# Shorter start and tail of the graph-layer pipeline: loads split over two queues, start-up products in idle PSUM banks, reordered prologue, early first block of the next graph, last graph's normalisation and store split

A Trainium2 kernel in raw Bass, reviewed for correctness before it was run.

## The reference

~~~python
import numpy as np
import jax
import jax.numpy as jnp
def _softmax(x, axis=-1):
    return jax.nn.softmax(x, axis=axis)
def _gelu(x):
    return jax.nn.gelu(x, approximate=True)
def _silu(x):
    return jax.nn.silu(x)
def _sigmoid(x):
    return jax.nn.sigmoid(x)
def _layernorm(x, axis=-1, eps=1e-05):
    m = jnp.mean(x, axis=axis, keepdims=True)
    v = jnp.var(x, axis=axis, keepdims=True)
    return (x - m) / jnp.sqrt(v + eps)
def _scatter_add(tgt, idx, src, axis=0):
    return tgt.at[idx].add(src)
def _segment_sum(src, seg, n):
    return jax.ops.segment_sum(src, seg, n)
kernel_name = 'mk_adj_resnorm_d1_adj_r2_3b1262'
def setup_inputs(seed: int=0):
    np.random.seed(seed)
    _w = jnp.asarray
    def _rec_inputs():
        import jax
        import jax.numpy as jnp
        _gk = jax.random.key(seed)
        x = -0.0002928 + 1 * jax.random.normal(jax.random.fold_in(_gk, 1), (16, 512, 256), jnp.float32)
        _w = (1.0 + jnp.arange(512, dtype=jnp.float32)) ** (-0.5)
        _w = _w / _w.mean()
        _pij = jnp.clip(0.015625 * _w[:, None] * _w[None, :], 0.0, 1.0)
        _a = jax.random.uniform(jax.random.fold_in(_gk, 2), (16, 512, 512)) < _pij
        _a = jnp.logical_or(_a, jnp.swapaxes(_a, -1, -2))
        _a = jnp.logical_or(_a, jnp.eye(512, dtype=bool))
        _af = _a.astype(jnp.float32)
        _af = _af * jax.random.uniform(jax.random.fold_in(_gk, 3), (16, 512, 512), jnp.float32, 0.05, 1)
        adj = _af
        return (x, adj)
    x, adj = _rec_inputs()
    def _L0_gnn_setup():
        import jax, jax.numpy as jnp
        import numpy as np
        B, N, DIN, DOUT, K = (4, 1024, 256, 256, 3)
        key = jax.random.key(seed)
        ks = jax.random.split(key, 8)
        X = jax.random.normal(ks[0], (B, N, DIN), dtype=jnp.float32)
        A = jax.random.uniform(ks[1], (B, N, N), dtype=jnp.float32)
        Wv = jax.random.normal(ks[2], (DIN, DOUT), dtype=jnp.float32) * 0.02
        bv = jax.random.normal(ks[3], (DOUT,), dtype=jnp.float32) * 0.02
        aw = jax.random.normal(ks[4], (2 * DOUT, 1), dtype=jnp.float32) * 0.05
        ab = jax.random.normal(ks[5], (1,), dtype=jnp.float32) * 0.05
        Wk = jax.random.normal(ks[6], (K, DIN, DOUT), dtype=jnp.float32) * 0.02
        bk = jax.random.normal(ks[7], (K, DOUT), dtype=jnp.float32) * 0.02
        return {'X': X, 'A': A, 'Wv': Wv, 'bv': bv, 'aw': aw, 'ab': ab, 'Wk': Wk, 'bk': bk}
    _L0_gnn_all = _L0_gnn_setup()
    _L0_gnn_in = {k: v for k, v in _L0_gnn_all.items() if k in ('Wv', 'bv', 'aw', 'ab', 'Wk', 'bk')}
    del _L0_gnn_all
    return {'x': x, 'adj': adj, 'L0_gnn_Wv': _L0_gnn_in['Wv'], 'L0_gnn_bv': _L0_gnn_in['bv'], 'L0_gnn_aw': _L0_gnn_in['aw'], 'L0_gnn_ab': _L0_gnn_in['ab'], 'L0_gnn_Wk': _L0_gnn_in['Wk'], 'L0_gnn_bk': _L0_gnn_in['bk']}
def reference(x, adj, L0_gnn_Wv, L0_gnn_bv, L0_gnn_aw, L0_gnn_ab, L0_gnn_Wk, L0_gnn_bk):
    import jax
    import jax.numpy as jnp
    def _L0_gnn_ref(X, A, Wv, bv, aw, ab, Wk, bk):
        import jax, jax.numpy as jnp
        import numpy as np
        B, N, DIN, DOUT, K = (4, 1024, 256, 256, 3)
        d = Wv.shape[1]
        Xw = X @ Wv + bv
        sj = Xw @ aw[:d, 0]
        si = Xw @ aw[d:, 0]
        e = jax.nn.leaky_relu(sj[:, None, :] + si[:, :, None] + ab[0], negative_slope=0.2)
        alpha_matrix = A * jnp.exp(e)
        transition = alpha_matrix / (jnp.sum(alpha_matrix, axis=-1, keepdims=True) + 1e-12)
        H = jnp.zeros(X.shape[:-1] + (d,), dtype=X.dtype)
        Xk = X
        for k in range(Wk.shape[0]):
            H = H + Xk @ Wk[k] + bk[k]
            Xk = jnp.einsum('bij,bjd->bid', transition, Xk)
        return jax.nn.relu(H)
    x = _layernorm(x + _L0_gnn_ref(x, adj, L0_gnn_Wv, L0_gnn_bv, L0_gnn_aw, L0_gnn_ab, L0_gnn_Wk, L0_gnn_bk), axis=-1)
    return x
_drawn_inputs = setup_inputs
def setup_inputs(seed=0):
    import zlib
    import numpy as np
    out = dict(_drawn_inputs(seed))
    spreads = {}
    factors = {'L0_gnn_Wv': 4.355, 'L0_gnn_bv': 23.591, 'L0_gnn_aw': 4.428}
    for name, (base, spread) in spreads.items():
        noise = np.random.default_rng([zlib.crc32(name.encode()), seed]).standard_normal(out[name].shape)
        drawn = base * np.exp(spread * noise) if base else spread * noise
        out[name] = jnp.asarray(drawn.astype(out[name].dtype))
    for name, factor in factors.items():
        out[name] = (out[name] * factor).astype(out[name].dtype)
    return out
~~~

## The kernel before

This version passed the check below.

~~~python
from contextlib import ExitStack
import concourse.bass as bass
from concourse import mybir
ALU = mybir.AluOpType
ACT = mybir.ActivationFunctionType
F32 = mybir.dt.float32
F32R = mybir.dt.float32r
P = 128
ROWSUM_EPS = 1e-12
LN_EPS = 1e-5
PAR = 2
def build(nc, xT, adjT, x, Wv, bv, aw, ab, Wk, bk, out):
    G, N, D = x.shape
    NB = N // P
    KB = D // P
    STEPS = Wk.shape[0]
    assert NB == 4 and KB == 2 and STEPS == 3 and G % 2 == 0
    WA = 2 * D
    WB = D + 2
    SJ, SI = D, D + 1
    U1 = D + 2
    PAIR = NB // 2
    xT_of = xT.rearrange("(q u) p k n -> q u p k n", u=PAR)
    adjT_of = adjT.rearrange("(q u) p b n -> q u p b n", u=PAR)
    x_of = x.rearrange("(q u) (p b) d -> q u p (b d)", u=PAR, b=NB)
    out_of = out.rearrange("(q u) (p b) d -> q u p (b d)", u=PAR, b=NB)
    def done(g4, n):
        return g4 + n
    with ExitStack() as ctx:
        def sb(name, shape, dt=F32):
            return ctx.enter_context(nc.sbuf_tensor(name, shape, dt))
        def ps(name, shape):
            return ctx.enter_context(nc.psum_tensor(name, shape, F32))
        def sem(name):
            return ctx.enter_context(nc.semaphore(name))
        w_raw = sb("w_raw", [P, KB, WA + WB])
        w_hi = sb("w_hi", [P, KB, WA + WB], F32R)
        w_lo = sb("w_lo", [P, KB, WA + WB], F32R)
        wv = sb("wv", [P, KB, D])
        aw_row = sb("aw_row", [P, 2, D])
        bv_row = sb("bv_row", [P, D])
        bk_row = sb("bk_row", [P, STEPS, D])
        ab_col = sb("ab_col", [P, 1])
        aw_sum = sb("aw_sum", [P, D])
        b01_row = sb("b01_row", [P, D])
        product = sb("product", [P, 5, D])
        c_col = sb("c_col", [P, 1])
        bias_row = sb("bias_row", [P, WB])
        ident = sb("ident", [P, P])
        xT_in = [sb(f"xT_in{u}", [P, KB, N]) for u in range(PAR)]
        adj_in = [sb(f"adj_in{u}", [P, NB, N]) for u in range(PAR)]
        x_in = [sb(f"x_in{u}", [P, NB, D]) for u in range(PAR)]
        xT_hi = [sb(f"xT_hi{u}", [P, KB, N], F32R) for u in range(PAR)]
        xT_lo = [sb(f"xT_lo{u}", [P, KB, N], F32R) for u in range(PAR)]
        g0s = [sb(f"g0s{u}", [P, NB, WB]) for u in range(PAR)]
        g1 = [sb(f"g1_{u}", [P, NB, D]) for u in range(PAR)]
        factors = [sb(f"factors{u}", [P, NB, 2]) for u in range(PAR)]
        g2_hi = [sb(f"g2_hi{u}", [P, NB, U1], F32R) for u in range(PAR)]
        g2_lo = [sb(f"g2_lo{u}", [P, NB, U1], F32R) for u in range(PAR)]
        alpha = sb("alpha", [P, NB, N])
        al_hi = [sb(f"al_hi{u}", [P, NB, N], F32R) for u in range(PAR)]
        al_lo = [sb(f"al_lo{u}", [P, NB, N], F32R) for u in range(PAR)]
        denom = sb("denom", [P, NB])
        rcp = [sb(f"rcp{u}", [P, NB]) for u in range(PAR)]
        rcp_f = sb("rcp_f", [P, NB])
        v = sb("v", [P, NB, D])
        v_hi = sb("v_hi", [P, NB, D], F32R)
        v_lo = sb("v_lo", [P, NB, D], F32R)
        h = sb("h", [P, NB, D])
        y = [sb(f"y{u}", [P, NB, D]) for u in range(PAR)]
        y_sum = sb("y_sum", [P, NB])
        dev_sum = sb("dev_sum", [P, NB])
        minus_half = sb("minus_half", [P, PAIR])
        var_eps = sb("var_eps", [P, NB])
        minus_mean = sb("minus_mean", [P, NB])
        rstd = sb("rstd", [P, NB])
        shift = sb("shift", [P, NB])
        res = [sb(f"res{u}", [P, NB, D]) for u in range(PAR)]
        ps_a = ps("ps_a", [P, 2, WA])
        ps_b = ps("ps_b", [P, 512])
        ps_z = ps("ps_z", [P, N])
        ps_u = ps("ps_u", [P, NB, 512])
        w_loaded = sem("w_loaded")
        small_loaded = sem("small_loaded")
        xT_loaded = [sem(f"xT_loaded{u}") for u in range(PAR)]
        adj_loaded = [sem(f"adj_loaded{u}") for u in range(PAR)]
        x_loaded = [sem(f"x_loaded{u}") for u in range(PAR)]
        stored = [sem(f"stored{u}") for u in range(PAR)]
        zeroed = sem("zeroed")
        ident_ready = sem("ident_ready")
        setup = sem("setup")
        w_hi_ready = sem("w_hi_ready")
        w_ready = sem("w_ready")
        xh_ready = sem("xh_ready")
        x_split = sem("x_split")
        wa_done = sem("wa_done")
        wb_done = sem("wb_done")
        g1_ready = sem("g1_ready")
        g2_ready = sem("g2_ready")
        g0s_ready = sem("g0s_ready")
        z_done = sem("z_done")
        factors_done = sem("factors_done")
        fh_ready = sem("fh_ready")
        f_ready = sem("f_ready")
        rcpf_done = sem("rcpf_done")
        exp_done = sem("exp_done")
        alpha_done = sem("alpha_done")
        alh_ready = sem("alh_ready")
        al_ready = sem("al_ready")
        t1_done = sem("t1_done")
        denom_done = sem("denom_done")
        rcp_done = sem("rcp_done")
        v_done = sem("v_done")
        vh_ready = sem("vh_ready")
        v_ready = sem("v_ready")
        t2_done = sem("t2_done")
        h_done = sem("h_done")
        y_done = sem("y_done")
        mean_done = sem("mean_done")
        dev_done = sem("dev_done")
        eps_done = sem("eps_done")
        rstd_done = sem("rstd_done")
        norm_ready = sem("norm_ready")
        res_ready = sem("res_ready")
        SMALL = 16 * 5
        block = ctx.enter_context(nc.Block())
        LOOPED = 4 * (G - 2)
        @block.sync
        def _(sp):
            def load_xT(q, u, first=False):
                if not first:
                    sp.wait_ge(x_split, done(8 * q + 4 * u, -4))
                sp.dma_start(xT_in[u][:, :, :], xT_of[q, u]).then_inc(xT_loaded[u], 16)
            def load_adj(q, u, first=False):
                if not first:
                    sp.wait_ge(alpha_done, done(8 * q + 4 * u, -4))
                sp.dma_start(adj_in[u][:, :, :], adjT_of[q, u]).then_inc(adj_loaded[u], 16)
            def load_x(q, u, first=False):
                if not first:
                    sp.wait_ge(y_done, done(8 * q + 4 * u, -4))
                sp.dma_start(x_in[u][:, :, :].rearrange("p b d -> p (b d)"), x_of[q, u]).then_inc(x_loaded[u], 16)
            sp.dma_start(wv[:, :, :], Wv.rearrange("(k p) n -> p k n", p=P)).then_inc(small_loaded, 16)
            sp.dma_start(aw_row[:, :, :].rearrange("p a d -> p (a d)"),
                         aw.rearrange("n a -> a n").partition_broadcast(P)).then_inc(small_loaded, 16)
            load_xT(0, 0, first=True)
            sp.dma_start(w_raw[:, :, WA:WA + D], Wk[0].rearrange("(k p) n -> p k n", p=P)).then_inc(w_loaded, 16)
            sp.dma_start(bv_row[:, :], bv.partition_broadcast(P)).then_inc(small_loaded, 16)
            sp.dma_start(ab_col[:, :], ab.partition_broadcast(P)).then_inc(small_loaded, 16)
            sp.dma_start(bk_row[:, :, :], bk.partition_broadcast(P)).then_inc(small_loaded, 16)
            for k in range(1, STEPS):
                sp.dma_start(w_raw[:, :, (k - 1) * D:k * D], Wk[k].rearrange("(k p) n -> p k n", p=P))\
                    .then_inc(w_loaded, 16)
            load_adj(0, 0, first=True)
            load_xT(0, 1, first=True)
            load_adj(0, 1, first=True)
            for u in range(PAR):
                load_xT(1, u)
                load_adj(1, u)
                load_x(0, u, first=True)
            with sp.Fori(2, G // PAR, 1) as q:
                for u in range(PAR):
                    load_xT(q, u)
                    load_adj(q, u)
                    load_x(q - 1, u)
            for u in range(PAR):
                load_x(G // PAR - 1, u)
        @block.gpsimd
        def _(pool):
            nc.gpsimd.memset(ident[:, :], 0.0).then_inc(zeroed, 1)
            pool.wait_ge(zeroed, 1)
            nc.gpsimd.affine_select(out=ident[:, :], in_=ident[:, :], compare_op=ALU.not_equal, fill=1.0, base=0,
                                    pattern=[[-1, P]], channel_multiplier=1).then_inc(ident_ready, 1)
            nc.gpsimd.memset(minus_half[:, :], -0.5).then_inc(zeroed, 1)
            pool.wait_ge(zeroed, 2)
            def norm(g4, half):
                rows = slice(2 * half, 2 * half + 2)
                n = done(g4, 2 * half + 2)
                pool.wait_ge(y_done, n)
                nc.gpsimd.tensor_scalar(minus_mean[:, rows], y_sum[:, rows], -1.0 / D, None, ALU.mult)\
                    .then_inc(mean_done, 2)
                pool.wait_ge(dev_done, n)
                nc.gpsimd.tensor_scalar(var_eps[:, rows], dev_sum[:, rows], 1.0 / D, LN_EPS, ALU.mult, ALU.add)\
                    .then_inc(eps_done, 2)
                if half == 0 and (not isinstance(g4, int) or g4 > 0):
                    pool.wait_ge(res_ready, g4)
                pool.wait_ge(eps_done, n)
                nc.gpsimd.tensor_tensor(rstd[:, rows], var_eps[:, rows], minus_half[:, :], ALU.pow)\
                    .then_inc(rstd_done, 2)
                pool.wait_ge(mean_done, n)
                pool.wait_ge(rstd_done, n)
                nc.gpsimd.tensor_tensor(shift[:, rows], minus_mean[:, rows], rstd[:, rows], ALU.mult)\
                    .then_inc(norm_ready, 2)
            norm(0, 0)
            norm(0, 1)
            with pool.Fori(4, 4 * G, 4) as g4:
                norm(g4, 0)
                norm(g4, 1)
        @block.tensor
        def _(pe):
            def products_a(g4, u):
                pe.wait_ge(x_split, done(g4, 4))
                for b in range(NB):
                    if b >= 2 or not isinstance(g4, int) or g4 >= 4:
                        pe.wait_ge(g2_ready, done(g4, b - 1))
                    rows = slice(b * P, (b + 1) * P)
                    for k in range(KB):
                        bank = ps_a[:, b % 2, :]
                        nc.tensor.matmul(bank, xT_hi[u][:, k, rows], w_hi[:, k, 0:WA], start=k == 0, stop=False)
                        nc.tensor.matmul(bank, xT_hi[u][:, k, rows], w_lo[:, k, 0:WA], start=False, stop=False)
                        last = nc.tensor.matmul(bank, xT_lo[u][:, k, rows], w_hi[:, k, 0:WA], start=False,
                                                stop=k == KB - 1)
                    last.then_inc(wa_done, 1)
            def products_b(g4, u, b):
                if b == 0:
                    pe.wait_ge(x_split, done(g4, 4))
                if not isinstance(g4, int) or g4 + b > 0:
                    pe.wait_ge(g0s_ready, done(g4, b))
                rows = slice(b * P, (b + 1) * P)
                for k in range(KB):
                    bank = ps_b[:, 0:WB]
                    cols = slice(WA, WA + WB)
                    nc.tensor.matmul(bank, xT_hi[u][:, k, rows], w_hi[:, k, cols], start=k == 0, stop=False)
                    nc.tensor.matmul(bank, xT_hi[u][:, k, rows], w_lo[:, k, cols], start=False, stop=False)
                    last = nc.tensor.matmul(bank, xT_lo[u][:, k, rows], w_hi[:, k, cols], start=False,
                                            stop=k == KB - 1)
                last.then_inc(wb_done, 1)
            def spread_si(g4, u):
                pe.wait_ge(g0s_ready, done(g4, 4))
                if not isinstance(g4, int) or g4 > 0:
                    pe.wait_ge(exp_done, g4)
                for b in range(NB):
                    last = nc.tensor.transpose(ps_z[:, b * P:(b + 1) * P],
                                               g0s[u][:, b, SI:SI + 1].to_broadcast([P, P]), ident[:, :])
                last.then_inc(z_done, 4)
            def apply_1(g4, u, b):
                if b == 0:
                    pe.wait_ge(al_ready, done(g4, 4))
                    pe.wait_ge(g2_ready, done(g4, 4))
                    pe.wait_ge(f_ready, done(g4, 4))
                if not isinstance(g4, int) or g4 > 0:
                    pe.wait_ge(h_done, done(g4, b - 3))
                cols = slice(b * P, (b + 1) * P)
                for j in range(NB):
                    nc.tensor.matmul(ps_u[:, b, 0:U1], al_hi[u][:, j, cols], g2_hi[u][:, j, :], start=j == 0,
                                     stop=False)
                    nc.tensor.matmul(ps_u[:, b, 0:U1], al_hi[u][:, j, cols], g2_lo[u][:, j, :], start=False,
                                     stop=False)
                    last = nc.tensor.matmul(ps_u[:, b, 0:U1], al_lo[u][:, j, cols], g2_hi[u][:, j, :], start=False,
                                            stop=j == NB - 1)
                last.then_inc(t1_done, 1)
            def apply_2(g4, u, b):
                if b == 0:
                    pe.wait_ge(v_ready, done(g4, 4))
                cols = slice(b * P, (b + 1) * P)
                for j in range(NB):
                    nc.tensor.matmul(ps_u[:, b, 0:D], al_hi[u][:, j, cols], v_hi[:, j, :], start=j == 0, stop=False)
                    nc.tensor.matmul(ps_u[:, b, 0:D], al_hi[u][:, j, cols], v_lo[:, j, :], start=False, stop=False)
                    last = nc.tensor.matmul(ps_u[:, b, 0:D], al_lo[u][:, j, cols], v_hi[:, j, :], start=False,
                                            stop=j == NB - 1)
                last.then_inc(t2_done, 1)
            pe.wait_ge(w_ready, 1)
            for b in range(NB):
                products_b(0, 0, b)
            pe.wait_ge(ident_ready, 1)
            spread_si(0, 0)
            pe.wait_ge(w_ready, 2)
            products_a(0, 0)
            for b in range(NB):
                products_b(4, 1, b)
            spread_si(4, 1)
            for b in range(NB):
                apply_1(0, 0, b)
            with pe.Fori(0, LOOPED, 8) as pair4:
                for u in range(PAR):
                    g4 = pair4 + 4 * u
                    products_a(g4 + 4, 1 - u)
                    for b in range(NB):
                        apply_2(g4, u, b)
                        products_b(g4 + 8, u, b)
                    apply_1(g4 + 4, 1 - u, 0)
                    spread_si(g4 + 8, u)
                    for b in range(1, NB):
                        apply_1(g4 + 4, 1 - u, b)
            products_a(LOOPED + 4, 1)
            for b in range(NB):
                apply_2(LOOPED, 0, b)
            for b in range(NB):
                apply_1(LOOPED + 4, 1, b)
            for b in range(NB):
                apply_2(LOOPED + 4, 1, b)
        @block.scalar
        def _(act):
            def split_x(g4, u, loads):
                act.wait_ge(xT_loaded[u], loads)
                if not isinstance(g4, int) or g4 >= 8:
                    act.wait_ge(wa_done, done(g4, -4))
                nc.scalar.activation(xT_hi[u][:, :, :], xT_in[u][:, :, :], ACT.Copy).then_inc(xh_ready, 4)
            def leave_a(g4, u, b):
                act.wait_ge(wa_done, done(g4, b + 1))
                if b == 0 and (not isinstance(g4, int) or g4 >= 8):
                    act.wait_ge(t1_done, done(g4, -4))
                    act.wait_ge(v_done, done(g4, -4))
                f = factors[u][:, b, 0:1]
                nc.scalar.activation(g2_hi[u][:, b, 0:D], ps_a[:, b % 2, D:WA], ACT.Copy, scale=f)
                nc.scalar.activation(g1[u][:, b, :], ps_a[:, b % 2, 0:D], ACT.Copy, scale=f).then_inc(g1_ready, 1)
            def factor(g4, u):
                act.wait_ge(g0s_ready, done(g4, 4))
                if not isinstance(g4, int) or g4 >= 8:
                    act.wait_ge(v_done, done(g4, -4))
                nc.scalar.activation(factors[u][:, :, :], g0s[u][:, :, D:WB], ACT.Exp, scale=0.25)\
                    .then_inc(factors_done, 4)
                act.wait_ge(factors_done, done(g4, 4))
                nc.scalar.activation(g2_hi[u][:, :, D:U1], factors[u][:, :, :], ACT.Copy).then_inc(fh_ready, 4)
            def exponential(g4, u, b):
                if b == 0:
                    act.wait_ge(z_done, done(g4, 4))
                    if not isinstance(g4, int) or g4 > 0:
                        act.wait_ge(al_ready, g4)
                nc.scalar.activation(alpha[:, b, :], ps_z[:, :], ACT.Exp, scale=-1.0, bias=g0s[u][:, b, SJ:SJ + 1])\
                    .then_inc(exp_done, 1)
            def alpha_high(g4, u, half):
                act.wait_ge(alpha_done, done(g4, 2 * half + 2))
                if half == 0 and (not isinstance(g4, int) or g4 >= 8):
                    act.wait_ge(t2_done, done(g4, -4))
                rows = slice(2 * half, 2 * half + 2)
                nc.scalar.activation(al_hi[u][:, rows, :], alpha[:, rows, :], ACT.Copy).then_inc(alh_ready, 2)
            def v_high(g4, half):
                act.wait_ge(v_done, done(g4, 2 * half + 2))
                if half == 0 and (not isinstance(g4, int) or g4 > 0):
                    act.wait_ge(t2_done, g4)
                rows = slice(2 * half, 2 * half + 2)
                nc.scalar.activation(v_hi[:, rows, :], v[:, rows, :], ACT.Copy).then_inc(vh_ready, 2)
            def deviations(g4, u, half, stores=0):
                act.wait_ge(mean_done, done(g4, 2 * half + 2))
                if half == 0 and (not isinstance(g4, int) or g4 >= 8):
                    act.wait_ge(stored[u], stores)
                for b in range(2 * half, 2 * half + 2):
                    nc.scalar.activation(res[u][:, b, :], y[u][:, b, :], ACT.Square, bias=minus_mean[:, b:b + 1],
                                         accum_out=dev_sum[:, b:b + 1]).then_inc(dev_done, 1)
            def normalise(g4, u, half):
                act.wait_ge(norm_ready, done(g4, 2 * half + 2))
                for b in range(2 * half, 2 * half + 2):
                    nc.scalar.activation(res[u][:, b, :], y[u][:, b, :], ACT.Identity, bias=shift[:, b:b + 1],
                                         scale=rstd[:, b:b + 1]).then_inc(res_ready, 1)
            def store(q, g4, u):
                act.wait_ge(res_ready, done(g4, 4))
                act.dma_start(out_of[q, u], res[u][:, :, :].rearrange("p b d -> p (b d)")).then_inc(stored[u], 16)
            split_x(0, 0, 16)
            act.wait_ge(setup, 4)
            act.wait_ge(w_loaded, 16 * STEPS)
            nc.scalar.activation(w_hi[:, :, WA:], w_raw[:, :, WA:], ACT.Copy).then_inc(w_hi_ready, 1)
            nc.scalar.activation(w_hi[:, :, 0:WA], w_raw[:, :, 0:WA], ACT.Copy).then_inc(w_hi_ready, 1)
            factor(0, 0)
            for b in range(NB):
                exponential(0, 0, b)
            leave_a(0, 0, 0)
            leave_a(0, 0, 1)
            split_x(4, 1, 16)
            leave_a(0, 0, 2)
            alpha_high(0, 0, 0)
            leave_a(0, 0, 3)
            alpha_high(0, 0, 1)
            factor(4, 1)
            for b in range(NB):
                exponential(4, 1, b)
            def step(q, g4, u, first=False, follow=2, xT_loads=0, stores=0):
                if follow >= 2:
                    split_x(g4 + 8, u, xT_loads)
                v_high(g4, 0)
                if follow >= 1:
                    leave_a(g4 + 4, 1 - u, 0)
                v_high(g4, 1)
                if follow >= 1:
                    for b in range(1, NB):
                        leave_a(g4 + 4, 1 - u, b)
                    alpha_high(g4 + 4, 1 - u, 0)
                    alpha_high(g4 + 4, 1 - u, 1)
                if not first:
                    deviations(g4 - 4, 1 - u, 1)
                    finish(q, g4 - 4, 1 - u)
                if follow >= 2:
                    factor(g4 + 8, u)
                    for b in range(NB):
                        exponential(g4 + 8, u, b)
                deviations(g4, u, 0, stores)
            def finish(q, g4, u):
                normalise(g4, u, 0)
                normalise(g4, u, 1)
                store(q, g4, u)
            LAST = G // PAR - 1
            step(0, 0, 0, first=True, xT_loads=32)
            step(0, 4, 1, xT_loads=32)
            with act.Fori(1, LAST, 1) as q:
                step(q - 1, 8 * q, 0, xT_loads=16 * q + 32, stores=16 * q)
                step(q, 8 * q + 4, 1, xT_loads=16 * q + 32, stores=16 * q)
            step(LAST - 1, LOOPED, 0, follow=1, stores=16 * LAST)
            step(LAST, LOOPED + 4, 1, follow=0, stores=16 * LAST)
            deviations(LOOPED + 4, 1, 1)
            finish(LAST, LOOPED + 4, 1)
            for u in range(PAR):
                act.wait_ge(stored[u], 8 * G)
        @block.vector
        def _(dve):
            def split_x(g4, u):
                dve.wait_ge(xh_ready, done(g4, 4))
                nc.vector.tensor_tensor(xT_lo[u][:, :, :], xT_in[u][:, :, :], xT_hi[u][:, :, :].bitcast(F32),
                                        ALU.subtract).then_inc(x_split, 4)
            def leave_b(g4, u, b):
                dve.wait_ge(wb_done, done(g4, b + 1))
                if not isinstance(g4, int) or g4 >= 8:
                    dve.wait_ge(h_done, done(g4, b - 7))
                nc.vector.tensor_tensor(g0s[u][:, b, :], ps_b[:, 0:WB], bias_row[:, :], ALU.add)\
                    .then_inc(g0s_ready, 1)
            def g2_low(g4, u, b):
                dve.wait_ge(g1_ready, done(g4, b + 1))
                nc.vector.scalar_tensor_tensor(g2_lo[u][:, b, 0:D], ps_a[:, b % 2, D:WA], factors[u][:, b, 0:1],
                                               g2_hi[u][:, b, 0:D].bitcast(F32), ALU.mult, ALU.subtract)\
                    .then_inc(g2_ready, 1)
            def f_low(g4, u):
                dve.wait_ge(fh_ready, done(g4, 4))
                nc.vector.tensor_tensor(g2_lo[u][:, :, D:U1], factors[u][:, :, :],
                                        g2_hi[u][:, :, D:U1].bitcast(F32), ALU.subtract).then_inc(f_ready, 4)
            def times_adj(g4, u, half, loads=0):
                dve.wait_ge(exp_done, done(g4, 2 * half + 2))
                if half == 0:
                    dve.wait_ge(adj_loaded[u], loads)
                two = alpha[:, 2 * half:2 * half + 2, :]
                nc.vector.scalar_tensor_tensor(two, two, 1.0, adj_in[u][:, 2 * half:2 * half + 2, :], ALU.max,
                                               ALU.mult)\
                    .then_inc(alpha_done, 2)
            def alpha_low(g4, u, half):
                dve.wait_ge(alh_ready, done(g4, 2 * half + 2))
                rows = slice(2 * half, 2 * half + 2)
                nc.vector.tensor_tensor(al_lo[u][:, rows, :], alpha[:, rows, :], al_hi[u][:, rows, :].bitcast(F32),
                                        ALU.subtract).then_inc(al_ready, 2)
            def row_sums(g4, u, half):
                rows = slice(2 * half, 2 * half + 2)
                dve.wait_ge(t1_done, done(g4, 2 * half + 2))
                nc.vector.scalar_tensor_tensor(denom[:, rows], factors[u][:, rows, 1], ROWSUM_EPS, ps_u[:, rows, D],
                                               ALU.mult, ALU.add).then_inc(denom_done, 2)
            def invert(g4, u, half):
                rows = slice(2 * half, 2 * half + 2)
                dve.wait_ge(denom_done, done(g4, 2 * half + 2))
                nc.vector.reciprocal(rcp[u][:, rows], denom[:, rows]).then_inc(rcp_done, 2)
            def invert_f(g4, u, half):
                rows = slice(2 * half, 2 * half + 2)
                dve.wait_ge(rcp_done, done(g4, 2 * half + 2))
                nc.vector.tensor_tensor(rcp_f[:, rows], rcp[u][:, rows], factors[u][:, rows, 0], ALU.mult)\
                    .then_inc(rcpf_done, 2)
            def combine(g4, u, half):
                dve.wait_ge(rcpf_done, done(g4, 2 * half + 2))
                for b in range(2 * half, 2 * half + 2):
                    nc.vector.scalar_tensor_tensor(v[:, b, :], ps_u[:, b, 0:D], rcp_f[:, b:b + 1], g1[u][:, b, :],
                                                   ALU.mult, ALU.add).then_inc(v_done, 1)
            def v_low(g4, half):
                dve.wait_ge(vh_ready, done(g4, 2 * half + 2))
                rows = slice(2 * half, 2 * half + 2)
                nc.vector.tensor_tensor(v_lo[:, rows, :], v[:, rows, :], v_hi[:, rows, :].bitcast(F32),
                                        ALU.subtract).then_inc(v_ready, 2)
            def hidden(g4, u, b):
                dve.wait_ge(t2_done, done(g4, b + 1))
                nc.vector.scalar_tensor_tensor(h[:, b, :], ps_u[:, b, 0:D], rcp[u][:, b:b + 1], g0s[u][:, b, 0:D],
                                               ALU.mult, ALU.add).then_inc(h_done, 1)
            def residual(g4, u, b, loads):
                dve.wait_ge(h_done, done(g4, b + 1))
                if b == 0:
                    dve.wait_ge(x_loaded[u], loads)
                    if not isinstance(g4, int) or g4 > 0:
                        dve.wait_ge(norm_ready, g4)
                    if not isinstance(g4, int) or g4 >= 8:
                        dve.wait_ge(res_ready, done(g4, -4))
                nc.vector.scalar_tensor_tensor(y[u][:, b, :], h[:, b, :], 0.0, x_in[u][:, b, :], ALU.max, ALU.add,
                                               accum_out=y_sum[:, b:b + 1]).then_inc(y_done, 1)
            nc.vector.memset(bias_row[:, SI:SI + 1], 0.0)
            dve.wait_ge(small_loaded, SMALL)
            for k in range(KB):
                for a in range(2):
                    nc.vector.tensor_tensor_reduce(out=product[:, 2 * k + a, :], in0=wv[:, k, :], in1=aw_row[:, a, :],
                                                   scale=0.8 if a == 0 else -0.8, scalar=0.0, op0=ALU.mult, op1=ALU.add,
                                                   accum_out=w_raw[:, k, WA + D + a:WA + D + a + 1])\
                        .then_inc(setup, 1)
            dve.wait_ge(w_hi_ready, 1)
            nc.vector.tensor_tensor(w_lo[:, :, WA:], w_raw[:, :, WA:], w_hi[:, :, WA:].bitcast(F32), ALU.subtract)\
                .then_inc(w_ready, 1)
            split_x(0, 0)
            nc.vector.tensor_tensor(aw_sum[:, :], aw_row[:, 0, :], aw_row[:, 1, :], ALU.add).then_inc(setup, 1)
            nc.vector.tensor_tensor(b01_row[:, :], bk_row[:, 0, :], bk_row[:, 1, :], ALU.add).then_inc(setup, 1)
            dve.wait_ge(setup, 6)
            nc.vector.tensor_tensor_reduce(out=product[:, 4, :], in0=bv_row[:, :], in1=aw_sum[:, :], scale=0.8,
                                           scalar=0.0, op0=ALU.mult, op1=ALU.add, accum_out=c_col[:, :])\
                .then_inc(setup, 1)
            nc.vector.tensor_tensor(bias_row[:, 0:D], b01_row[:, :], bk_row[:, 2, :], ALU.add).then_inc(setup, 1)
            dve.wait_ge(setup, 8)
            nc.vector.scalar_tensor_tensor(bias_row[:, SJ:SJ + 1], ab_col[:, :], 0.8, c_col[:, :], ALU.mult, ALU.add)\
                .then_inc(setup, 1)
            dve.wait_ge(setup, 9)
            leave_b(0, 0, 0)
            leave_b(0, 0, 1)
            leave_b(0, 0, 2)
            leave_b(0, 0, 3)
            dve.wait_ge(w_hi_ready, 2)
            nc.vector.tensor_tensor(w_lo[:, :, 0:WA], w_raw[:, :, 0:WA], w_hi[:, :, 0:WA].bitcast(F32), ALU.subtract)\
                .then_inc(w_ready, 1)
            f_low(0, 0)
            g2_low(0, 0, 0)
            g2_low(0, 0, 1)
            times_adj(0, 0, 0, 16)
            split_x(4, 1)
            g2_low(0, 0, 2)
            times_adj(0, 0, 1, 16)
            g2_low(0, 0, 3)
            alpha_low(0, 0, 0)
            alpha_low(0, 0, 1)
            for b in range(NB):
                leave_b(4, 1, b)
            row_sums(0, 0, 0)
            invert(0, 0, 0)
            invert_f(0, 0, 0)
            combine(0, 0, 0)
            times_adj(4, 1, 0, 16)
            def step(g4, u, follow=2, x_loads=8 * G, adj_loads=8 * G):
                if follow >= 1:
                    f_low(g4 + 4, 1 - u)
                row_sums(g4, u, 1)
                invert(g4, u, 1)
                invert_f(g4, u, 1)
                combine(g4, u, 1)
                if follow >= 1:
                    g2_low(g4 + 4, 1 - u, 0)
                v_low(g4, 0)
                v_low(g4, 1)
                if follow >= 1:
                    g2_low(g4 + 4, 1 - u, 1)
                    times_adj(g4 + 4, 1 - u, 1)
                    g2_low(g4 + 4, 1 - u, 2)
                if follow >= 2:
                    split_x(g4 + 8, u)
                if follow >= 1:
                    g2_low(g4 + 4, 1 - u, 3)
                hidden(g4, u, 0)
                if follow >= 2:
                    leave_b(g4 + 8, u, 0)
                if follow >= 1:
                    alpha_low(g4 + 4, 1 - u, 0)
                hidden(g4, u, 1)
                if follow >= 2:
                    leave_b(g4 + 8, u, 1)
                if follow >= 1:
                    alpha_low(g4 + 4, 1 - u, 1)
                hidden(g4, u, 2)
                residual(g4, u, 0, x_loads)
                if follow >= 2:
                    leave_b(g4 + 8, u, 2)
                residual(g4, u, 1, x_loads)
                hidden(g4, u, 3)
                residual(g4, u, 2, x_loads)
                if follow >= 2:
                    leave_b(g4 + 8, u, 3)
                residual(g4, u, 3, x_loads)
                if follow >= 2:
                    times_adj(g4 + 8, u, 0, adj_loads)
                if follow >= 1:
                    row_sums(g4 + 4, 1 - u, 0)
                    invert(g4 + 4, 1 - u, 0)
                    invert_f(g4 + 4, 1 - u, 0)
                    combine(g4 + 4, 1 - u, 0)
            step(0, 0, x_loads=16, adj_loads=32)
            step(4, 1, x_loads=16, adj_loads=32)
            with dve.Fori(8, LOOPED, 8) as pair4:
                for u in range(PAR):
                    step(pair4 + 4 * u, u, x_loads=2 * pair4 + 16, adj_loads=2 * pair4 + 32)
            step(LOOPED, 0, follow=1)
            step(LOOPED + 4, 1, follow=0)
def kernel(x, adj, L0_gnn_Wv, L0_gnn_bv, L0_gnn_aw, L0_gnn_ab, L0_gnn_Wk, L0_gnn_bk):
    import numpy as np
    import concourse.bacc as bacc
    from concourse.bass_utils import run_bass_kernel_spmd
    x, adj = np.asarray(x), np.asarray(adj)
    G, N, D = x.shape
    NB, KB = N // P, D // P
    xT = np.ascontiguousarray(x.reshape(G, P, NB, KB, P).transpose(0, 4, 3, 2, 1)).reshape(G, P, KB, N)
    adjT = np.ascontiguousarray(adj.reshape(G, P, NB, P, NB).transpose(0, 3, 4, 2, 1)).reshape(G, P, NB, N)
    arrays = {"xT": xT, "adjT": adjT, "x": x, "Wv": L0_gnn_Wv, "bv": L0_gnn_bv, "aw": L0_gnn_aw, "ab": L0_gnn_ab,
              "Wk": L0_gnn_Wk, "bk": L0_gnn_bk}
    arrays = {k: np.ascontiguousarray(a) for k, a in arrays.items()}
    nc = bacc.Bacc("TRN2", target_bir_lowering=False, num_devices=1)
    ins = [nc.dram_tensor(f"{k}_dram", a.shape, mybir.dt.from_np(a.dtype), kind="ExternalInput").ap()
           for k, a in arrays.items()]
    out = nc.dram_tensor("out_dram", x.shape, F32, kind="ExternalOutput").ap()
    build(nc, *ins, out)
    r = run_bass_kernel_spmd(nc, [{f"{k}_dram": a for k, a in arrays.items()}], core_ids=[0])
    return r.results[0]["out_dram"]
~~~

## The change

The change shortens the pipeline's fill and drain. At the start it divides the weight loads over finer semaphores and two issuing engines, warms the Exp table, and puts the first two graphs' `products_b` into the idle `ps_u` banks so that four blocks run without waiting for `ps_b`. In the steady state the tensor engine issues the next graph's first `products_a` block before the last `apply_1`, and Pool computes both means before the variance work. At the end, `apply_2` of the last graph starts on the first half of `v`. The last normalisation is divided between ScalarE and VectorE, and each half is stored when it is ready.

~~~diff
--- before.py
+++ after.py
@@ -68,8 +68,9 @@
         v_lo = sb("v_lo", [P, NB, D], F32R)
         h = sb("h", [P, NB, D])
         y = [sb(f"y{u}", [P, NB, D]) for u in range(PAR)]
         y_sum = sb("y_sum", [P, NB])
+        warm = sb("warm", [P, 1])
         dev_sum = sb("dev_sum", [P, NB])
         minus_half = sb("minus_half", [P, PAIR])
         var_eps = sb("var_eps", [P, NB])
         minus_mean = sb("minus_mean", [P, NB])
@@ -80,9 +81,11 @@
         ps_b = ps("ps_b", [P, 512])
         ps_z = ps("ps_z", [P, N])
         ps_u = ps("ps_u", [P, NB, 512])
         w_loaded = sem("w_loaded")
-        small_loaded = sem("small_loaded")
+        w12_loaded = sem("w12_loaded")
+        v_loaded = sem("v_loaded")
+        rows_loaded = sem("rows_loaded")
         xT_loaded = [sem(f"xT_loaded{u}") for u in range(PAR)]
         adj_loaded = [sem(f"adj_loaded{u}") for u in range(PAR)]
         x_loaded = [sem(f"x_loaded{u}") for u in range(PAR)]
         stored = [sem(f"stored{u}") for u in range(PAR)]
@@ -121,9 +124,8 @@
         eps_done = sem("eps_done")
         rstd_done = sem("rstd_done")
         norm_ready = sem("norm_ready")
         res_ready = sem("res_ready")
-        SMALL = 16 * 5
         block = ctx.enter_context(nc.Block())
         LOOPED = 4 * (G - 2)
         @block.sync
         def _(sp):
@@ -138,21 +140,18 @@
             def load_x(q, u, first=False):
                 if not first:
                     sp.wait_ge(y_done, done(8 * q + 4 * u, -4))
                 sp.dma_start(x_in[u][:, :, :].rearrange("p b d -> p (b d)"), x_of[q, u]).then_inc(x_loaded[u], 16)
-            sp.dma_start(wv[:, :, :], Wv.rearrange("(k p) n -> p k n", p=P)).then_inc(small_loaded, 16)
-            sp.dma_start(aw_row[:, :, :].rearrange("p a d -> p (a d)"),
-                         aw.rearrange("n a -> a n").partition_broadcast(P)).then_inc(small_loaded, 16)
-            load_xT(0, 0, first=True)
+            sp.dma_start(wv[:, :, :], Wv.rearrange("(k p) n -> p k n", p=P)).then_inc(v_loaded, 16)
             sp.dma_start(w_raw[:, :, WA:WA + D], Wk[0].rearrange("(k p) n -> p k n", p=P)).then_inc(w_loaded, 16)
-            sp.dma_start(bv_row[:, :], bv.partition_broadcast(P)).then_inc(small_loaded, 16)
-            sp.dma_start(ab_col[:, :], ab.partition_broadcast(P)).then_inc(small_loaded, 16)
-            sp.dma_start(bk_row[:, :, :], bk.partition_broadcast(P)).then_inc(small_loaded, 16)
+            sp.dma_start(bv_row[:, :], bv.partition_broadcast(P)).then_inc(rows_loaded, 16)
+            sp.dma_start(ab_col[:, :], ab.partition_broadcast(P)).then_inc(rows_loaded, 16)
+            sp.dma_start(bk_row[:, :, :], bk.partition_broadcast(P)).then_inc(rows_loaded, 16)
             for k in range(1, STEPS):
                 sp.dma_start(w_raw[:, :, (k - 1) * D:k * D], Wk[k].rearrange("(k p) n -> p k n", p=P))\
-                    .then_inc(w_loaded, 16)
+                    .then_inc(w12_loaded, 16)
+            load_xT(0, 1, first=True)
             load_adj(0, 0, first=True)
-            load_xT(0, 1, first=True)
             load_adj(0, 1, first=True)
             for u in range(PAR):
                 load_xT(1, u)
                 load_adj(1, u)
@@ -171,14 +170,16 @@
             nc.gpsimd.affine_select(out=ident[:, :], in_=ident[:, :], compare_op=ALU.not_equal, fill=1.0, base=0,
                                     pattern=[[-1, P]], channel_multiplier=1).then_inc(ident_ready, 1)
             nc.gpsimd.memset(minus_half[:, :], -0.5).then_inc(zeroed, 1)
             pool.wait_ge(zeroed, 2)
-            def norm(g4, half):
-                rows = slice(2 * half, 2 * half + 2)
-                n = done(g4, 2 * half + 2)
-                pool.wait_ge(y_done, n)
+            def mean(g4, half):
+                rows = slice(2 * half, 2 * half + 2)
+                pool.wait_ge(y_done, done(g4, 2 * half + 2))
                 nc.gpsimd.tensor_scalar(minus_mean[:, rows], y_sum[:, rows], -1.0 / D, None, ALU.mult)\
                     .then_inc(mean_done, 2)
+            def norm(g4, half):
+                rows = slice(2 * half, 2 * half + 2)
+                n = done(g4, 2 * half + 2)
                 pool.wait_ge(dev_done, n)
                 nc.gpsimd.tensor_scalar(var_eps[:, rows], dev_sum[:, rows], 1.0 / D, LN_EPS, ALU.mult, ALU.add)\
                     .then_inc(eps_done, 2)
                 if half == 0 and (not isinstance(g4, int) or g4 > 0):
@@ -189,18 +190,20 @@
                 pool.wait_ge(mean_done, n)
                 pool.wait_ge(rstd_done, n)
                 nc.gpsimd.tensor_tensor(shift[:, rows], minus_mean[:, rows], rstd[:, rows], ALU.mult)\
                     .then_inc(norm_ready, 2)
-            norm(0, 0)
-            norm(0, 1)
-            with pool.Fori(4, 4 * G, 4) as g4:
+            def both(g4):
+                mean(g4, 0)
+                mean(g4, 1)
                 norm(g4, 0)
                 norm(g4, 1)
+            both(0)
+            with pool.Fori(4, 4 * G, 4) as g4:
+                both(g4)
         @block.tensor
         def _(pe):
-            def products_a(g4, u):
-                pe.wait_ge(x_split, done(g4, 4))
-                for b in range(NB):
+            def products_a(g4, u, blocks):
+                for b in blocks:
                     if b >= 2 or not isinstance(g4, int) or g4 >= 4:
                         pe.wait_ge(g2_ready, done(g4, b - 1))
                     rows = slice(b * P, (b + 1) * P)
                     for k in range(KB):
@@ -209,16 +212,18 @@
                         nc.tensor.matmul(bank, xT_hi[u][:, k, rows], w_lo[:, k, 0:WA], start=False, stop=False)
                         last = nc.tensor.matmul(bank, xT_lo[u][:, k, rows], w_hi[:, k, 0:WA], start=False,
                                                 stop=k == KB - 1)
                     last.then_inc(wa_done, 1)
-            def products_b(g4, u, b):
+            def products_b(g4, u, b, start=False):
                 if b == 0:
                     pe.wait_ge(x_split, done(g4, 4))
-                if not isinstance(g4, int) or g4 + b > 0:
+                if not start:
                     pe.wait_ge(g0s_ready, done(g4, b))
+                elif g4 > 0:
+                    pe.wait_ge(g0s_ready, done(g4, b - 3))
                 rows = slice(b * P, (b + 1) * P)
+                bank = ps_u[:, b, 0:WB] if start else ps_b[:, 0:WB]
                 for k in range(KB):
-                    bank = ps_b[:, 0:WB]
                     cols = slice(WA, WA + WB)
                     nc.tensor.matmul(bank, xT_hi[u][:, k, rows], w_hi[:, k, cols], start=k == 0, stop=False)
                     nc.tensor.matmul(bank, xT_hi[u][:, k, rows], w_lo[:, k, cols], start=False, stop=False)
                     last = nc.tensor.matmul(bank, xT_lo[u][:, k, rows], w_hi[:, k, cols], start=False,
@@ -238,8 +243,10 @@
                     pe.wait_ge(g2_ready, done(g4, 4))
                     pe.wait_ge(f_ready, done(g4, 4))
                 if not isinstance(g4, int) or g4 > 0:
                     pe.wait_ge(h_done, done(g4, b - 3))
+                else:
+                    pe.wait_ge(g0s_ready, done(4, b + 1))
                 cols = slice(b * P, (b + 1) * P)
                 for j in range(NB):
                     nc.tensor.matmul(ps_u[:, b, 0:U1], al_hi[u][:, j, cols], g2_hi[u][:, j, :], start=j == 0,
                                      stop=False)
@@ -247,48 +254,58 @@
                                      stop=False)
                     last = nc.tensor.matmul(ps_u[:, b, 0:U1], al_lo[u][:, j, cols], g2_hi[u][:, j, :], start=False,
                                             stop=j == NB - 1)
                 last.then_inc(t1_done, 1)
-            def apply_2(g4, u, b):
-                if b == 0:
-                    pe.wait_ge(v_ready, done(g4, 4))
+            def apply_2(g4, u, b, sources=range(NB)):
+                pe.wait_ge(v_ready, done(g4, max(sources) + 1))
+                if max(sources) < NB - 1:
+                    pe.wait_ge(v_done, done(g4, b + 1))
                 cols = slice(b * P, (b + 1) * P)
-                for j in range(NB):
+                for j in sources:
                     nc.tensor.matmul(ps_u[:, b, 0:D], al_hi[u][:, j, cols], v_hi[:, j, :], start=j == 0, stop=False)
                     nc.tensor.matmul(ps_u[:, b, 0:D], al_hi[u][:, j, cols], v_lo[:, j, :], start=False, stop=False)
                     last = nc.tensor.matmul(ps_u[:, b, 0:D], al_lo[u][:, j, cols], v_hi[:, j, :], start=False,
                                             stop=j == NB - 1)
-                last.then_inc(t2_done, 1)
+                if NB - 1 in sources:
+                    last.then_inc(t2_done, 1)
+            ALL = range(NB)
             pe.wait_ge(w_ready, 1)
-            for b in range(NB):
-                products_b(0, 0, b)
+            for b in ALL:
+                products_b(0, 0, b, start=True)
+            pe.wait_ge(w_ready, 2)
+            products_a(0, 0, [0])
             pe.wait_ge(ident_ready, 1)
             spread_si(0, 0)
-            pe.wait_ge(w_ready, 2)
-            products_a(0, 0)
-            for b in range(NB):
-                products_b(4, 1, b)
+            products_a(0, 0, ALL[1:])
+            for b in ALL:
+                products_b(4, 1, b, start=True)
+            apply_1(0, 0, 0)
             spread_si(4, 1)
-            for b in range(NB):
-                apply_1(0, 0, b)
+            apply_1(0, 0, 1)
+            apply_1(0, 0, 2)
+            products_a(4, 1, [0])
+            apply_1(0, 0, 3)
             with pe.Fori(0, LOOPED, 8) as pair4:
                 for u in range(PAR):
                     g4 = pair4 + 4 * u
-                    products_a(g4 + 4, 1 - u)
-                    for b in range(NB):
+                    products_a(g4 + 4, 1 - u, ALL[1:])
+                    for b in ALL:
                         apply_2(g4, u, b)
                         products_b(g4 + 8, u, b)
                     apply_1(g4 + 4, 1 - u, 0)
                     spread_si(g4 + 8, u)
-                    for b in range(1, NB):
-                        apply_1(g4 + 4, 1 - u, b)
-            products_a(LOOPED + 4, 1)
-            for b in range(NB):
+                    apply_1(g4 + 4, 1 - u, 1)
+                    apply_1(g4 + 4, 1 - u, 2)
+                    products_a(g4 + 8, u, [0])
+                    apply_1(g4 + 4, 1 - u, 3)
+            products_a(LOOPED + 4, 1, ALL[1:])
+            for b in ALL:
                 apply_2(LOOPED, 0, b)
-            for b in range(NB):
+            for b in ALL:
                 apply_1(LOOPED + 4, 1, b)
-            for b in range(NB):
-                apply_2(LOOPED + 4, 1, b)
+            for sources in (ALL[:2], ALL[2:]):
+                for b in ALL:
+                    apply_2(LOOPED + 4, 1, b, sources)
         @block.scalar
         def _(act):
             def split_x(g4, u, loads):
                 act.wait_ge(xT_loaded[u], loads)
@@ -344,19 +361,27 @@
                                          scale=rstd[:, b:b + 1]).then_inc(res_ready, 1)
             def store(q, g4, u):
                 act.wait_ge(res_ready, done(g4, 4))
                 act.dma_start(out_of[q, u], res[u][:, :, :].rearrange("p b d -> p (b d)")).then_inc(stored[u], 16)
+            act.dma_start(aw_row[:, :, :].rearrange("p a d -> p (a d)"),
+                          aw.rearrange("n a -> a n").partition_broadcast(P)).then_inc(v_loaded, 16)
+            act.dma_start(xT_in[0][:, :, :], xT_of[0, 0]).then_inc(xT_loaded[0], 16)
+            act.wait_ge(ident_ready, 1)
+            nc.scalar.activation(warm[:, :], ident[:, 0:1], ACT.Exp)
             split_x(0, 0, 16)
             act.wait_ge(setup, 4)
-            act.wait_ge(w_loaded, 16 * STEPS)
+            act.wait_ge(w_loaded, 16)
             nc.scalar.activation(w_hi[:, :, WA:], w_raw[:, :, WA:], ACT.Copy).then_inc(w_hi_ready, 1)
+            act.wait_ge(w12_loaded, 32)
             nc.scalar.activation(w_hi[:, :, 0:WA], w_raw[:, :, 0:WA], ACT.Copy).then_inc(w_hi_ready, 1)
+            split_x(4, 1, 16)
             factor(0, 0)
-            for b in range(NB):
-                exponential(0, 0, b)
+            exponential(0, 0, 0)
+            exponential(0, 0, 1)
             leave_a(0, 0, 0)
+            exponential(0, 0, 2)
             leave_a(0, 0, 1)
-            split_x(4, 1, 16)
+            exponential(0, 0, 3)
             leave_a(0, 0, 2)
             alpha_high(0, 0, 0)
             leave_a(0, 0, 3)
             alpha_high(0, 0, 1)
@@ -395,22 +420,29 @@
                 step(q, 8 * q + 4, 1, xT_loads=16 * q + 32, stores=16 * q)
             step(LAST - 1, LOOPED, 0, follow=1, stores=16 * LAST)
             step(LAST, LOOPED + 4, 1, follow=0, stores=16 * LAST)
             deviations(LOOPED + 4, 1, 1)
-            finish(LAST, LOOPED + 4, 1)
-            for u in range(PAR):
-                act.wait_ge(stored[u], 8 * G)
+            for half in range(2):
+                if half == 0:
+                    normalise(LOOPED + 4, 1, 0)
+                act.wait_ge(res_ready, done(LOOPED + 4, 2) if half == 0 else done(LOOPED + 4, 4))
+                cols = slice(half * PAIR * D, (half + 1) * PAIR * D)
+                act.dma_start(out_of[LAST, 1][:, cols], res[1][:, :, :].rearrange("p b d -> p (b d)")[:, cols])\
+                    .then_inc(stored[1], 16)
+            act.wait_ge(stored[0], 8 * G)
+            act.wait_ge(stored[1], 8 * G + 16)
         @block.vector
         def _(dve):
             def split_x(g4, u):
                 dve.wait_ge(xh_ready, done(g4, 4))
                 nc.vector.tensor_tensor(xT_lo[u][:, :, :], xT_in[u][:, :, :], xT_hi[u][:, :, :].bitcast(F32),
                                         ALU.subtract).then_inc(x_split, 4)
-            def leave_b(g4, u, b):
+            def leave_b(g4, u, b, start=False):
                 dve.wait_ge(wb_done, done(g4, b + 1))
                 if not isinstance(g4, int) or g4 >= 8:
                     dve.wait_ge(h_done, done(g4, b - 7))
-                nc.vector.tensor_tensor(g0s[u][:, b, :], ps_b[:, 0:WB], bias_row[:, :], ALU.add)\
+                bank = ps_u[:, b, 0:WB] if start else ps_b[:, 0:WB]
+                nc.vector.tensor_tensor(g0s[u][:, b, :], bank, bias_row[:, :], ALU.add)\
                     .then_inc(g0s_ready, 1)
             def g2_low(g4, u, b):
                 dve.wait_ge(g1_ready, done(g4, b + 1))
                 nc.vector.scalar_tensor_tensor(g2_lo[u][:, b, 0:D], ps_a[:, b % 2, D:WA], factors[u][:, b, 0:1],
@@ -471,19 +503,20 @@
                         dve.wait_ge(res_ready, done(g4, -4))
                 nc.vector.scalar_tensor_tensor(y[u][:, b, :], h[:, b, :], 0.0, x_in[u][:, b, :], ALU.max, ALU.add,
                                                accum_out=y_sum[:, b:b + 1]).then_inc(y_done, 1)
             nc.vector.memset(bias_row[:, SI:SI + 1], 0.0)
-            dve.wait_ge(small_loaded, SMALL)
+            dve.wait_ge(v_loaded, 32)
             for k in range(KB):
                 for a in range(2):
                     nc.vector.tensor_tensor_reduce(out=product[:, 2 * k + a, :], in0=wv[:, k, :], in1=aw_row[:, a, :],
                                                    scale=0.8 if a == 0 else -0.8, scalar=0.0, op0=ALU.mult, op1=ALU.add,
                                                    accum_out=w_raw[:, k, WA + D + a:WA + D + a + 1])\
                         .then_inc(setup, 1)
+            split_x(0, 0)
             dve.wait_ge(w_hi_ready, 1)
             nc.vector.tensor_tensor(w_lo[:, :, WA:], w_raw[:, :, WA:], w_hi[:, :, WA:].bitcast(F32), ALU.subtract)\
                 .then_inc(w_ready, 1)
-            split_x(0, 0)
+            dve.wait_ge(rows_loaded, 48)
             nc.vector.tensor_tensor(aw_sum[:, :], aw_row[:, 0, :], aw_row[:, 1, :], ALU.add).then_inc(setup, 1)
             nc.vector.tensor_tensor(b01_row[:, :], bk_row[:, 0, :], bk_row[:, 1, :], ALU.add).then_inc(setup, 1)
             dve.wait_ge(setup, 6)
             nc.vector.tensor_tensor_reduce(out=product[:, 4, :], in0=bv_row[:, :], in1=aw_sum[:, :], scale=0.8,
@@ -493,32 +526,31 @@
             dve.wait_ge(setup, 8)
             nc.vector.scalar_tensor_tensor(bias_row[:, SJ:SJ + 1], ab_col[:, :], 0.8, c_col[:, :], ALU.mult, ALU.add)\
                 .then_inc(setup, 1)
             dve.wait_ge(setup, 9)
-            leave_b(0, 0, 0)
-            leave_b(0, 0, 1)
-            leave_b(0, 0, 2)
-            leave_b(0, 0, 3)
+            leave_b(0, 0, 0, start=True)
             dve.wait_ge(w_hi_ready, 2)
             nc.vector.tensor_tensor(w_lo[:, :, 0:WA], w_raw[:, :, 0:WA], w_hi[:, :, 0:WA].bitcast(F32), ALU.subtract)\
                 .then_inc(w_ready, 1)
+            for b in range(1, NB):
+                leave_b(0, 0, b, start=True)
             f_low(0, 0)
+            split_x(4, 1)
             g2_low(0, 0, 0)
+            times_adj(0, 0, 0, 16)
             g2_low(0, 0, 1)
-            times_adj(0, 0, 0, 16)
-            split_x(4, 1)
+            times_adj(0, 0, 1)
             g2_low(0, 0, 2)
-            times_adj(0, 0, 1, 16)
+            alpha_low(0, 0, 0)
             g2_low(0, 0, 3)
-            alpha_low(0, 0, 0)
             alpha_low(0, 0, 1)
             for b in range(NB):
-                leave_b(4, 1, b)
+                leave_b(4, 1, b, start=True)
+            times_adj(4, 1, 0, 16)
             row_sums(0, 0, 0)
             invert(0, 0, 0)
             invert_f(0, 0, 0)
             combine(0, 0, 0)
-            times_adj(4, 1, 0, 16)
             def step(g4, u, follow=2, x_loads=8 * G, adj_loads=8 * G):
                 if follow >= 1:
                     f_low(g4 + 4, 1 - u)
                 row_sums(g4, u, 1)
@@ -570,8 +602,12 @@
                 for u in range(PAR):
                     step(pair4 + 4 * u, u, x_loads=2 * pair4 + 16, adj_loads=2 * pair4 + 32)
             step(LOOPED, 0, follow=1)
             step(LOOPED + 4, 1, follow=0)
+            dve.wait_ge(norm_ready, 4 * G)
+            for b in range(PAIR, NB):
+                nc.vector.tensor_scalar(res[1][:, b, :], y[1][:, b, :], rstd[:, b:b + 1], shift[:, b:b + 1],
+                                        ALU.mult, ALU.add).then_inc(res_ready, 1)
 def kernel(x, adj, L0_gnn_Wv, L0_gnn_bv, L0_gnn_aw, L0_gnn_ab, L0_gnn_Wk, L0_gnn_bk):
     import numpy as np
     import concourse.bacc as bacc
     from concourse.bass_utils import run_bass_kernel_spmd
~~~

## The check

The check is the build for the chip, then a run in the instruction-level simulator with its race detector on. The run must end, and the outputs must be finite and agree with the reference within bounds. The ways it can end:

A. it passes
B. a data race: two accesses to the same memory (SBUF, PSUM or DRAM) that nothing orders, a PSUM bank conflict among them
C. a semaphore race: a wait that different increments can meet, or an increment or clear that is not ordered with a wait and can change what the wait sees
D. deadlock or hang: instructions wait on each other for ever, whether the build finds the cycle, the simulator stops, or the run times out
E. NaN or inf turns up in an output or on the way
F. wrong values: finite, but they differ from the reference by more than the check allows
G. a read of memory that was never written or still holds another tile's data, or an access out of bounds
H. the build refuses the kernel: no space, an operand or instruction that the hardware rules do not allow, or a check of the builder such as low-precision accumulation
I. the chip stops the program with an error

## The review, before the run

**Tail, `res_ready` (least trusted).** Until now only ScalarE's `normalise` raised `res_ready`. The tail adds a second producer: VectorE runs `dve.wait_ge(norm_ready, 4 * G)` and then two `tensor_scalar` instructions, each with `.then_inc(res_ready, 1)`.

With G = 16 the count stands at 60 after graph 14. ScalarE's `normalise(LOOPED + 4, 1, 0)` adds two, and VectorE adds two. ScalarE then waits for `done(LOOPED + 4, 2)` = 62 and issues the store of blocks 0 and 1.

Nothing makes VectorE's increments come after that wait, or after ScalarE's two activations. VectorE needs `norm_ready` 64, which needs `dev_done` 64. ScalarE issues those deviations before `normalise`. Pool waits for `res_ready` only in half 0, and only for 60. So 62 can be reached by two ScalarE increments, by one from each engine, or by both from VectorE.

In the last two cases the DMA may read `res[1][:, 0:2, :]` while an activation is still writing it. The engines run close together here: two activations on one side, three small Pool operations and a VectorE operation on the other. The wait for 64 needs all four increments and is sound. The wait for 62 is not.

**Tail, other data.** VectorE's writes to `res[1]` blocks 2 and 3 follow the Square scratch writes through `dev_done` → Pool → `norm_ready`. The same chain covers `rstd`, `shift` and `y`. `stored[1]` gets seven full stores and two halves, 9·16 = 144 = `8 * G + 16`.

**Load semaphores.**
- `v_loaded` 32, `rows_loaded` 48 and `w12_loaded` 32 each wait for the total, and `w_loaded` has a single DMA. No partial count is used.
- `xT_loaded[0]` is raised first from ScalarE's queue. The next load comes from SP after `x_split` ≥ 4, hence after the first was consumed.

**`ps_u` at the start.**
- `products_b(4, 1, b)` waits for `g0s_ready` ≥ b+1, which `leave_b(0, 0, b)` gives after it reads bank b.
- `apply_1(0, 0, b)` waits for `done(4, b + 1)` = 5+b, which is the second read of that bank. Both are safe.

**`ps_a`.** The early `products_a(g4 + 8, u, [0])` waits for `g2_ready` ≥ g4+7, the last read of bank 0 (block 2 of graph g4+4). Its dropped `x_split` wait is covered by `products_b` earlier on the same engine. `wa_done` still counts four per graph in order. `split_x` waits for all four blocks before it reuses `xT_hi`.

**Split `apply_2`.** The first pass needs `v_ready` ≥ 62 and `v_done` ≥ 61+b, so bank b has been read by `combine`. The second pass uses `start=False` in the same bank, and no other group starts there between the passes. The Trainium skill's PSUM page confines the clearing of written-bits to one bank, so four open groups in four banks do not disturb each other. `t2_done` rises only on the second pass.

**Pool order.** `mean(g4, 1)` now precedes `norm(g4, 0)`. Its overwrite of `minus_mean` is safe: `norm(g4-4, 1)` already waited for the deviations, and `y_done` implies `norm_ready` of the previous graph. It needs only `y_done` g4+4, which does not depend on this graph's norm.

**Prologue deadlock trace.** VectorE's wait for `w_hi_ready` 2 needs only loads, `ident_ready` and `setup` 4. `f_low` needs `factor(0, 0)`, which needs `g0s_ready` 4, already given. `times_adj(4, 1, 0)` needs `spread_si(4, 1)`, which follows `apply_1(0, 0, 0)`; that needs `al_ready` 4, `g2_ready` 4 and `g0s_ready` 5, all raised earlier by VectorE. No cycle was found.

**Space, shapes, numerics.** About 187 KiB per partition is used, and PSUM still takes eight banks. `y * rstd + shift` equals the ScalarE form. `warm` reads `ident` after `ident_ready`. The output slices cover columns 0–511 and 512–1023.

Chances: A 0.19, B 0.10, C 0.64, D 0.02, E 0.01, F 0.01, G 0.01, H 0.02, I 0.00

Forecast: C

## The result

The version failed with a semaphore race.

~~~text
SemaphoreRace: DVE (I-1778) increments semaphore 147:res_ready from 62 to 63 and is not ordered after Activation (I-1271)'s wait for it >= 62, which can be met by Activation (I-1268) (incremented it to 61), Activation (I-1269) (incremented it to 62) and also by Activation (I-1268) (incremented it to 61) and this update: on hardware the wait may pass after either.
~~~

## The repair

A later version passed the same check. Against the failing version:

~~~diff
--- before.py
+++ after.py
@@ -125,6 +125,7 @@
         rstd_done = sem("rstd_done")
         norm_ready = sem("norm_ready")
         res_ready = sem("res_ready")
+        last_half = sem("last_half")
         block = ctx.enter_context(nc.Block())
         LOOPED = 4 * (G - 2)
         @block.sync
@@ -424,7 +425,9 @@
             for half in range(2):
                 if half == 0:
                     normalise(LOOPED + 4, 1, 0)
-                act.wait_ge(res_ready, done(LOOPED + 4, 2) if half == 0 else done(LOOPED + 4, 4))
+                    act.wait_ge(res_ready, done(LOOPED + 4, 2))
+                else:
+                    act.wait_ge(last_half, PAIR)
                 cols = slice(half * PAIR * D, (half + 1) * PAIR * D)
                 act.dma_start(out_of[LAST, 1][:, cols], res[1][:, :, :].rearrange("p b d -> p (b d)")[:, cols])\
                     .then_inc(stored[1], 16)
@@ -606,7 +609,7 @@
             dve.wait_ge(norm_ready, 4 * G)
             for b in range(PAIR, NB):
                 nc.vector.tensor_scalar(res[1][:, b, :], y[1][:, b, :], rstd[:, b:b + 1], shift[:, b:b + 1],
-                                        ALU.mult, ALU.add).then_inc(res_ready, 1)
+                                        ALU.mult, ALU.add).then_inc(last_half, 1)
 def kernel(x, adj, L0_gnn_Wv, L0_gnn_bv, L0_gnn_aw, L0_gnn_ab, L0_gnn_Wk, L0_gnn_bk):
     import numpy as np
     import concourse.bacc as bacc
~~~

## Which parts matter

Each of these was run through the same check:

- only the part of the repair at lines 128 to 128 (from `block = ctx.enter_context(nc.Block())`) of the failing version: failed with a semaphore race, as before
- the repair without its part at lines 427 to 427 (from `act.wait_ge(res_ready, done(LOOPED + 4, 2) if half == 0 else done(LOOP`) of the failing version: deadlocked ("DeadlockException: Deadlock detected! / simulate(): machine quiescent with 5 timeline(s) still parked — deadlock: /   core 0 I-1273: parked on SemWait { wait: SyncWait { sync_type: semaphore, id: 147, ant_name: Some("res_ready"), wait_mode: sem_ge_imm, wait_value: Some(64), wait_reg: None }, receive_overhead_ns: 4 }")
- the repair without its part at lines 609 to 609 (from `ALU.mult, ALU.add).then_inc(res_ready, 1)`) of the failing version: failed with a semaphore race, as before

## Why

The fault is in the tail, where `res_ready` gets a second producer while a wait still uses a partial count of it.

ScalarE runs `normalise(LOOPED + 4, 1, 0)`, which raises `res_ready` twice. It then waits with `act.wait_ge(res_ready, done(LOOPED + 4, 2) if half == 0 else done(LOOPED + 4, 4))` before each half of the store. VectorE ends with `dve.wait_ge(norm_ready, 4 * G)` and two `tensor_scalar` instructions, each with `.then_inc(res_ready, 1)`.

The numbers, with G = 16: `LOOPED` is 56, and graphs 0 to 14 leave the count at 60. The first half-store waits for 62, the second for 64. Four increments remain, two from each engine.

VectorE's increments depend on `norm_ready` reaching 64. That follows from Pool's last `norm`, which needs `dev_done` 64. ScalarE issues those deviations before `normalise`, so nothing puts VectorE's increments after ScalarE's two activations or after the wait for 62.

The tool's message matches this. Activation (I-1268) and (I-1269) take the count to 61 and 62, which identifies them as the two activations of that `normalise`. I-1271 is the only wait for `res_ready` 62. In the simulated order DVE (I-1778) came next, from 62 to 63. The tool adds that I-1268 "and this update" could have met the wait equally well. Then I-1269 might still be unfinished when the store of blocks 0 and 1 is issued. By the code, two VectorE increments could meet it as well; the message does not name that case.

The repair adds a semaphore, `last_half`, raised only by the two `tensor_scalar` instructions. The second half-store waits for `act.wait_ge(last_half, PAIR)`, which is the full count of 2. `res_ready` again has ScalarE as its only producer, so 62 means both activations have completed. This cures the fault rather than silencing the check: each store now waits on increments from the instructions that wrote its half of `res[1]`.

The partial runs separate the roles:
- The declaration alone leaves the race, as expected.
- Without the changed increment, VectorE still raises `res_ready`, and the race is reported as before. That edit removes the race.
- Without the changed wait, the run deadlocks. In ScalarE's code the two activations come first, then the wait for 62, then the wait for 64. VectorE's last two instructions now raise `last_half`. No instruction is left to take `res_ready` past 62, so ScalarE stays parked on 64, as the message says of I-1273. It is a missing producer, not a cycle. That edit is needed so that the second store waits where the increments now go.

The rest of the change stays as it was in the version that passed: the split load semaphores, `ps_u` at the start, the early `products_a` block, the split `apply_2` and Pool's reordering. None of it has to do with this failure.

Two things are not settled. No run shows the early store returning wrong data, since the simulated order was the intended one. No other cure was tried, for example ordering VectorE's increments behind ScalarE's store (not run).

## On a chip

It could do harm on a chip: the store of the last graph's blocks 0 and 1 could start while an activation is still writing `res[1]`, and send out the Square scratch left there by `deviations`. This rests on the code and on the Trainium skill's PSUM page, which says a sequencer waits only for earlier instructions to be dispatched, not completed; so ScalarE's program order does not protect the DMA. How often the order would go wrong is not shown.

## The review in hindsight

The forecast was C and the cause was right. The deciding step was to count the producers of `res_ready` after the change instead of checking only that the totals add up. The review noted that "Until now only ScalarE's `normalise` raised `res_ready`", set the base at 60, and asked which pairs of increments could give 62.

It then followed VectorE's wait in the tail, `norm_ready` 64, back to deviations that ScalarE issues before `normalise`. That showed nothing holds VectorE's increments behind ScalarE's activations or its wait for 62. The mixed case it listed, "by one from each engine", is the one the tool names. It also kept the sound wait for 64 apart from the unsound wait for 62, and the tool's complaint is about 62 only.

The areas it closed, among them `ps_u`, `ps_a`, the split `apply_2` and the load semaphores, are unchanged in the version that passed.

## What to carry to other kernels

When work moves from one engine to another, check every semaphore the moved instruction still raises. If two engines now raise it and nothing orders their increments, a wait below the full total may be met by the wrong ones, even when the totals agree. Give the second producer its own semaphore and move its waiter in the same edit; moving only the increment left the old wait starved, and the run deadlocked.
